# Semaphore declarations regrouped, and the vector engine's final divide, residual and statistics sequence of the sparse path reordered

A Trainium2 kernel in raw Bass, reviewed for correctness before it was run.

## The reference

~~~python
import numpy as np
import jax
import jax.numpy as jnp
def _softmax(x, axis=-1):
    return jax.nn.softmax(x, axis=axis)
def _gelu(x):
    return jax.nn.gelu(x, approximate=True)
def _silu(x):
    return jax.nn.silu(x)
def _sigmoid(x):
    return jax.nn.sigmoid(x)
def _layernorm(x, axis=-1, eps=1e-05):
    m = jnp.mean(x, axis=axis, keepdims=True)
    v = jnp.var(x, axis=axis, keepdims=True)
    return (x - m) / jnp.sqrt(v + eps)
def _scatter_add(tgt, idx, src, axis=0):
    return tgt.at[idx].add(src)
def _segment_sum(src, seg, n):
    return jax.ops.segment_sum(src, seg, n)
kernel_name = 'mk_adj_resnorm_d2_adj_r2_8bcbf5'
def setup_inputs(seed: int=0):
    np.random.seed(seed)
    _w = jnp.asarray
    def _rec_inputs():
        import jax
        import jax.numpy as jnp
        _gk = jax.random.key(seed)
        x = -0.003407 + 1.001 * jax.random.normal(jax.random.fold_in(_gk, 1), (512, 128), jnp.float32)
        _w = (1.0 + jnp.arange(512, dtype=jnp.float32)) ** (-0.5)
        _w = _w / _w.mean()
        _pij = jnp.clip(0.00390625 * _w[:, None] * _w[None, :], 0.0, 1.0)
        _a = jax.random.uniform(jax.random.fold_in(_gk, 2), (512, 512)) < _pij
        adj = _a.astype(jnp.int32)
        return (x, adj)
    x, adj = _rec_inputs()
    def _L0_gnn_setup():
        import jax, jax.numpy as jnp
        import numpy as np
        N = 512
        H = 128
        key = jax.random.key(seed)
        k1, k2, k3, k4, k5, k6, k7 = jax.random.split(key, 7)
        s = 1.0 / np.sqrt(H)
        node_features = jax.random.normal(k1, (N, H), dtype=jnp.float32)
        adjacency_matrix = jax.random.randint(k2, (N, N), 0, 2, dtype=jnp.int32)
        edge_table = jax.random.normal(k3, (N * N, H), dtype=jnp.float32)
        w_ih = jax.random.uniform(k4, (3 * H, H), minval=-s, maxval=s, dtype=jnp.float32)
        w_hh = jax.random.uniform(k5, (3 * H, H), minval=-s, maxval=s, dtype=jnp.float32)
        b_ih = jax.random.uniform(k6, (3 * H,), minval=-s, maxval=s, dtype=jnp.float32)
        b_hh = jax.random.uniform(k7, (3 * H,), minval=-s, maxval=s, dtype=jnp.float32)
        return {'node_features': node_features, 'adjacency_matrix': adjacency_matrix, 'edge_table': edge_table, 'w_ih': w_ih, 'w_hh': w_hh, 'b_ih': b_ih, 'b_hh': b_hh}
    _L0_gnn_all = _L0_gnn_setup()
    _L0_gnn_in = {k: v for k, v in _L0_gnn_all.items() if k in ('edge_table', 'w_ih', 'w_hh', 'b_ih', 'b_hh')}
    del _L0_gnn_all
    def _L1_gnn_setup():
        import jax, jax.numpy as jnp
        import numpy as np
        NUM_NODES = 3072
        INPUT_DIM = 128
        OUTPUT_DIM = 128
        NUM_HEADS = 4
        HEAD_DIM = OUTPUT_DIM // NUM_HEADS
        NEG_INF = -9000000000000000.0
        key = jax.random.key(seed)
        k_x, k_adj, k_W, k_a = jax.random.split(key, 4)
        x = jax.random.normal(k_x, (NUM_NODES, INPUT_DIM), dtype=jnp.float32)
        adj = jax.random.randint(k_adj, (NUM_NODES, NUM_NODES), 0, 2, dtype=jnp.int32)
        W = jax.random.uniform(k_W, (NUM_HEADS, INPUT_DIM, HEAD_DIM), dtype=jnp.float32, minval=-1.0, maxval=1.0) * np.sqrt(6.0 / INPUT_DIM)
        a = jax.random.uniform(k_a, (NUM_HEADS, 2 * HEAD_DIM, 1), dtype=jnp.float32, minval=-1.0, maxval=1.0) * np.sqrt(6.0 / (2 * HEAD_DIM))
        return {'x': x, 'adj': adj, 'W': W, 'a': a}
    _L1_gnn_all = _L1_gnn_setup()
    _L1_gnn_in = {k: v for k, v in _L1_gnn_all.items() if k in ('W', 'a')}
    del _L1_gnn_all
    return {'x': x, 'adj': adj, 'L0_gnn_edge_table': _L0_gnn_in['edge_table'], 'L0_gnn_w_ih': _L0_gnn_in['w_ih'], 'L0_gnn_w_hh': _L0_gnn_in['w_hh'], 'L0_gnn_b_ih': _L0_gnn_in['b_ih'], 'L0_gnn_b_hh': _L0_gnn_in['b_hh'], 'L1_gnn_W': _L1_gnn_in['W'], 'L1_gnn_a': _L1_gnn_in['a']}
def reference(x, adj, L0_gnn_edge_table, L0_gnn_w_ih, L0_gnn_w_hh, L0_gnn_b_ih, L0_gnn_b_hh, L1_gnn_W, L1_gnn_a):
    import jax
    import jax.numpy as jnp
    def _L0_gnn_ref(node_features, adjacency_matrix, edge_table, w_ih, w_hh, b_ih, b_hh):
        import jax, jax.numpy as jnp
        import numpy as np
        N = 512
        H = 128
        n, h = node_features.shape
        T = edge_table.reshape(n, n, h)
        adj = adjacency_matrix.astype(node_features.dtype)
        agg = jnp.einsum('ij,jh,ijh->ih', adj, node_features, T)
        gi = agg @ w_ih.T + b_ih
        gh = node_features @ w_hh.T + b_hh
        ir, iz, in_ = jnp.split(gi, 3, axis=-1)
        hr, hz, hn = jnp.split(gh, 3, axis=-1)
        r = jax.nn.sigmoid(ir + hr)
        z = jax.nn.sigmoid(iz + hz)
        nn_ = jnp.tanh(in_ + r * hn)
        return (1.0 - z) * nn_ + z * node_features
    def _L1_gnn_ref(x, adj, W, a):
        import jax, jax.numpy as jnp
        import numpy as np
        NUM_NODES = 3072
        INPUT_DIM = 128
        OUTPUT_DIM = 128
        NUM_HEADS = 4
        HEAD_DIM = OUTPUT_DIM // NUM_HEADS
        NEG_INF = -9000000000000000.0
        H, Din, d = W.shape
        N = x.shape[0]
        h = jnp.einsum('ni,hid->hnd', x, W)
        a_dst = a[:, :d, 0]
        a_src = a[:, d:, 0]
        s_dst = jnp.einsum('hnd,hd->hn', h, a_dst)
        s_src = jnp.einsum('hnd,hd->hn', h, a_src)
        energy = jax.nn.leaky_relu(s_src[:, :, None] + s_dst[:, None, :], negative_slope=0.2)
        energy = jnp.where(adj[None] > 0, energy, NEG_INF)
        attention = jax.nn.softmax(energy, axis=-1)
        h_prime = jnp.einsum('hij,hjd->hid', attention, h)
        return jnp.reshape(h_prime, (N, H * d))
    x = _layernorm(x + _L0_gnn_ref(x, adj, L0_gnn_edge_table, L0_gnn_w_ih, L0_gnn_w_hh, L0_gnn_b_ih, L0_gnn_b_hh), axis=-1)
    x = _layernorm(x + _L1_gnn_ref(x, adj, L1_gnn_W, L1_gnn_a), axis=-1)
    return x
_drawn_inputs = setup_inputs
def setup_inputs(seed=0):
    import zlib
    import numpy as np
    out = dict(_drawn_inputs(seed))
    spreads = {}
    factors = {'L0_gnn_b_ih': 2.838, 'L0_gnn_b_hh': 4.706}
    for name, (base, spread) in spreads.items():
        noise = np.random.default_rng([zlib.crc32(name.encode()), seed]).standard_normal(out[name].shape)
        drawn = base * np.exp(spread * noise) if base else spread * noise
        out[name] = jnp.asarray(drawn.astype(out[name].dtype))
    for name, factor in factors.items():
        out[name] = (out[name] * factor).astype(out[name].dtype)
    return out
~~~

## The kernel before

This version passed the check below.

Parts that the change does not touch are left out, as marked.

~~~python
from contextlib import ExitStack
import concourse.bass as bass
from concourse import mybir
F32 = mybir.dt.float32
F16 = mybir.dt.float16
BF16 = mybir.dt.bfloat16
U32 = mybir.dt.uint32
I32 = mybir.dt.int32
ALU = mybir.AluOpType
ACT = mybir.ActivationFunctionType
P = 128
EPS = 1e-5
SLOPE = 0.2
NEG = -1e30
POS_MAX = 2040.0
AX = mybir.AxisListType.X
def build_gnn(nc, x, adj, edge_table, w_ih, w_hh, b_ih, b_hh, w_gat, a_gat, out):
    N, H = x.shape
    Q = N // P
    NH, _, D = w_gat.shape
    G = 4
    NBUF = 2
    NC = 9
    B = 3
    CPE = 5
    NB = NC // B
    S = NC * P
    BROWS = 96
    BS = B * P
    NGROUP = N // G
    AHEAD = 2
    assert H == P and NH * D == H and Q == 4
    with ExitStack() as ctx:
        def sb(name, shape, dt=F32):
            return ctx.enter_context(nc.sbuf_tensor(name, shape, dt))
        def ps(name, shape, dt=F32):
            return ctx.enter_context(nc.psum_tensor(name, shape, dt))
        def sem(name):
            return ctx.enter_context(nc.semaphore(name))
# ... lines 40 to 136 left out
        g_t = sb("g_t", [P, Q, H])
        g_t2 = sb("g_t2", [P, Q, H])
        st6 = sb("st6", [P, Q, 2, 6])
        mv = sb("mv", [P, Q, 2])
        epsv = sb("epsv", [P, Q])
        mhalf = sb("mhalf", [P, Q])
        rstd = sb("rstd", [P, Q])
        x1 = sb("x1", [P, Q, H])
        x1T = sb("x1T", [P, Q, P])
        x1T_il = x1T[:].rearrange("h t p -> h (t p)").rearrange("h (s q) -> h q s", q=Q)
        h3 = sb("h3", [P, 3, Q, H], BF16)
        hres = y
        h_sb = g_t
        u_sb = sb("u_sb", [P, Q, 2 * NH])
        vm = T_buf[:].rearrange("p b g f -> p (b g f)")[:, 0:NH * N].rearrange("p (n j) -> p n j", n=NH)
        vmax = sb("vmax", [P, NH])
        m1 = sb("m1", [P, NH])
        nmax = sb("nmax", [P, NH])
        e_sb = T_buf[:].rearrange("p b g f -> p (b g f)")[:, NH * N:2 * NH * N].rearrange("p (n j) -> p n j", n=NH)
        p_sb = prod[:].rearrange("p b g f -> p (b g f)")[:, 0:NH * N].rearrange("p (n j) -> p n j", n=NH)
        rsum = sb("rsum", [P, NH])
        rinv = sb("rinv", [P, NH])
        pT = prod[:].rearrange("p b g f -> p (b g f)")[:, NH * N:2 * NH * N].rearrange("p (n q i) -> p n q i", n=NH, q=Q)
        hp = g_t2
        out_sb = g_n
        ps_gate = [ps(f"ps_gate{k}", [P, Q, H]) for k in range(4)]
        ps_v = ps_gate
        ps_t = [ps(f"ps_t{k}", [P, 4, P]) for k in range(2)]
        ps_a = ps("ps_a", [P, Q, P])
        ps_b = ps("ps_b", [P, 512])
        sel_bank = [ps_t[k][:].rearrange("p q i -> p (q i)") for k in range(2)]
        xg_bank = [ps_a[:].rearrange("p q i -> p (q i)"), sel_bank[0]]
        rrow_bank = sel_bank + [xg_bank[0]]
        proj_bank = [t.rearrange("p q f -> p (q f)")[:, 0:2 * (H + 2 * NH)].rearrange("p (q f) -> p q f", q=2)
                     for t in (ps_a[:], ps_gate[1][:])]
        agg_bank = ps_b[:]
        z_bank = ps_gate[0][:].rearrange("p q h -> p (q h)")
        mean_bank = ps_b[0:1, 0:H]
        zT_bank = [ps_b[:], ps_a[:].rearrange("p q i -> p (q i)"), ps_gate[1][:].rearrange("p q h -> p (q h)")]
        hg_bank = [ps_gate[2][:].rearrange("p q h -> p (q h)"), ps_gate[3][:].rearrange("p q h -> p (q h)"),
                   ps_gate[1][:].rearrange("p q h -> p (q h)")]
        num_bank = [ps_t[k][:].rearrange("p q i -> p (q i)")[:, 0:2 * (H + NH)].rearrange("p (q f) -> p q f", q=2)
                    for k in range(2)]
        row_bank = ps_gate[3][:].rearrange("p q h -> p (q h)")
        ps_ab = [ps_a[:].rearrange("p q i -> p (q i)"), ps_b[:]]
        s_x = sem("s_x"); s_xi = sem("s_xi"); s_adj = [sem(f"s_adj{q}") for q in range(Q)]; s_w = sem("s_w"); s_bias = sem("s_bias"); s_ac = sem("s_ac")
        s_T = [sem(f"s_T{b}") for b in range(NBUF)]
        s_const = sem("s_const"); s_bz = sem("s_bz"); s_bsum = sem("s_bsum"); s_bhi = sem("s_bhi"); s_bres = sem("s_bres"); s_bmid = sem("s_bmid"); s_bias3 = sem("s_bias3"); s_abd = sem("s_abd")
        s_wide = sem("s_wide"); s_wa = sem("s_wa"); s_wacp = sem("s_wacp")
        s_adjf = sem("s_adjf"); s_neg = sem("s_neg")
        s_tp = sem("s_tp"); s_tc = sem("s_tc")
        s_prod = sem("s_prod"); s_acol = sem("s_acol"); s_agg = sem("s_agg"); s_aggc = sem("s_aggc")
        s_gate = sem("s_gate"); s_rz = sem("s_rz"); s_dv = sem("s_dv"); s_nn = sem("s_nn"); s_npre = sem("s_npre")
        s_var = sem("s_var"); s_rstd = sem("s_rstd"); s_x1 = sem("s_x1")
        s_h = sem("s_h"); s_hc = sem("s_hc"); s_v = sem("s_v")
        s_e = sem("s_e"); s_p = sem("s_p"); s_pt = sem("s_pt"); s_ptc = sem("s_ptc"); s_att = sem("s_att")
        s_slot = sem("s_slot"); s_whh = sem("s_whh"); s_sidx = sem("s_sidx"); s_xs = [sem(f"s_xs{c}") for c in range(NC)]; s_h3 = sem("s_h3"); s_hres = sem("s_hres"); s_hnc = sem("s_hnc"); s_basec = sem("s_basec"); s_adjTp = sem("s_adjTp"); s_adjT = sem("s_adjT"); s_x1T = sem("s_x1T"); s_uc = sem("s_uc"); s_ri = sem("s_ri"); s_iota = sem("s_iota"); s_c16 = sem("s_c16"); s_x3 = sem("s_x3"); s_scan = sem("s_scan"); s_sq = sem("s_sq")
        s_sum = sem("s_sum"); s_base = sem("s_base"); s_tot = sem("s_tot"); s_flag = sem("s_flag"); s_pos = sem("s_pos")
        s_hn = sem("s_hn"); s_row = sem("s_row"); s_sel = sem("s_sel"); s_cnt = sem("s_cnt"); s_idx = sem("s_idx")
        s_cast = sem("s_cast"); s_jr = sem("s_jr"); s_jrc = sem("s_jrc"); s_col = sem("s_col"); s_c32 = sem("s_c32")
        s_rr = sem("s_rr"); s_rrc = sem("s_rrc"); s_xg = sem("s_xg"); s_xgc = sem("s_xgc")
        s_edge = [sem(f"s_edge{c}") for c in range(NC)]
        s_ep = sem("s_ep"); s_rT = sem("s_rT"); s_aggs = sem("s_aggs"); s_aggT = sem("s_aggT")
        s_emp = sem("s_emp"); s_er = sem("s_er"); s_erc = sem("s_erc"); s_new = sem("s_new")
        s_uv3 = sem("s_uv3"); s_z = sem("s_z"); s_zs = sem("s_zs"); s_zT = sem("s_zT"); s_zm = sem("s_zm"); s_mT = sem("s_mT")
        s_hg = sem("s_hg"); s_mean = sem("s_mean"); s_meanc = sem("s_meanc"); s_ze = sem("s_ze"); s_pe = sem("s_pe")
        s_vals = sem("s_vals"); s_num = sem("s_num"); s_ds = sem("s_ds"); s_dd = sem("s_dd"); s_pl = sem("s_pl")
        s_il = sem("s_il"); s_rnum = sem("s_rnum"); s_v3 = sem("s_v3"); s_vhi = sem("s_vhi"); s_vres = sem("s_vres"); s_vmid = sem("s_vmid"); s_o = sem("s_o"); s_out = sem("s_out")
        x_v = x.rearrange("(p q) h -> p q h", q=Q)
        out_v = out.rearrange("(t p) h -> p t h", p=P)
        adj_v = adj.rearrange("(p q) j -> p q j", q=Q)
        T_v = edge_table.rearrange("(i p q) h -> i p (q h)", p=P, q=Q)
        block = ctx.enter_context(nc.Block())
        def batch(b):
            return slice(b * BS, (b + 1) * BS)
        @block.sync
        def _(sp):
            for q in range(Q):
                sp.dma_start(adj_i[:, q], adj_v[:, q]).then_inc(s_adj[q], 16)
            sp.dma_start(x_sb[:], x.rearrange("(t p) h -> p t h", p=P)).then_inc(s_x, 16)
            sp.dma_start(whh_sb[:], w_hh.rearrange("(g p) h -> p g h", p=P)).then_inc(s_whh, 16)
            sp.dma_start(wih_sb[:], w_ih.rearrange("(g p) h -> p g h", p=P)).then_inc(s_w, 16)
            sp.dma_start(wcat[:, 0:H].rearrange("p (n d) -> p n d", n=NH), w_gat.rearrange("n p d -> p n d"))\
                .then_inc(s_w, 16)
            sp.dma_start(x_il[:], x_v).then_inc(s_xi, 16)
            with nc.allow_non_contiguous_dma(reason="256 attention weights"):
                for n in range(NH):
                    sp.dma_start(a_col[n * D:(n + 1) * D, :],
                                 a_gat[n, :, 0].rearrange("(k d) -> d k", k=2)).then_inc(s_ac, 16)
            sp.wait_ge(s_flag, 1)
            sparse = sp.value_load(flag[0:1, 0:1], min_val=0, max_val=1)
            with sp.If(sparse == 0):
                for b in range(NBUF):
                    sp.dma_start(T_buf[:, b], T_v[b * G:(b + 1) * G].rearrange("i p f -> p i f")).then_inc(s_T[b], 16)
                with sp.Fori(0, NGROUP // NBUF - 1) as it:
                    for b in range(NBUF):
                        sp.wait_ge(s_prod, it * NBUF + b + 1)
                        src = T_v[bass.ds((it * NBUF + b + NBUF) * G, G)].rearrange("i p f -> p i f")
                        sp.dma_start(T_buf[:, b], src).then_inc(s_T[b], 16)
            for k in range(2):
                sp.wait_ge(s_o, 2 * k + 2)
                sp.dma_start(out_v[:, 2 * k:2 * k + 2], out_sb[:, 2 * k:2 * k + 2]).then_inc(s_out, 16)
            sp.wait_ge(s_out, 32)
        @block.gpsimd
        def _(pool):
            nc.gpsimd.memset(ident[:], 0.0).then_inc(s_const, 1)
            nc.gpsimd.memset(headmask[:], 1.0).then_inc(s_const, 1)
            nc.gpsimd.memset(upper16[:], 0.0).then_inc(s_const, 1)
            nc.gpsimd.iota(iota_s[:], [[1, S]], base=0, channel_multiplier=0,
                           allow_small_or_imprecise_dtypes=True).then_inc(s_iota, 1)
            nc.gpsimd.iota(node_id[:], [[1, Q]], base=0, channel_multiplier=Q,
                           allow_small_or_imprecise_dtypes=True).then_inc(s_iota, 1)
            nc.gpsimd.iota(slot_id[:], [[P, NC]], base=0, channel_multiplier=1,
                           allow_small_or_imprecise_dtypes=True).then_inc(s_iota, 1)
            pool.wait_ge(s_const, 3)
            nc.gpsimd.affine_select(out=ident[:], in_=ident[:], compare_op=ALU.not_equal, fill=1.0, base=0,
                                    pattern=[[-1, P]], channel_multiplier=1).then_inc(s_const, 1)
            nc.gpsimd.affine_select(out=headmask[:], in_=headmask[:], compare_op=ALU.is_ge, fill=0.0, base=0,
                                    pattern=[[-D, NH]], channel_multiplier=1).then_inc(s_const, 1)
            nc.gpsimd.affine_select(out=upper16[:], in_=upper16[:], compare_op=ALU.is_ge, fill=1.0, base=0,
                                    pattern=[[-1, P]], channel_multiplier=1).then_inc(s_const, 1)
            pool.wait_ge(s_const, 6)
            nc.gpsimd.affine_select(out=headmask[:], in_=headmask[:], compare_op=ALU.is_ge, fill=0.0, base=D - 1,
                                    pattern=[[D, NH]], channel_multiplier=-1).then_inc(s_const, 1)
            pool.wait_ge(s_bias, 48)
            nc.gpsimd.tensor_tensor(bias4[:, 0:2], bias4[:, 0:2], bias_hh[:], ALU.add).then_inc(s_bsum, 1)
            pool.wait_ge(s_bhi, 1)
            nc.gpsimd.tensor_tensor(bias_lo[:], bias4[:], bias3[:], ALU.subtract).then_inc(s_bres, 1)
            pool.wait_ge(s_bres, 1)
            pool.wait_ge(s_xi, 16)
            nc.gpsimd.tensor_copy(x3[:, 0], x_il[:]).then_inc(s_x3, 1)
            pool.wait_ge(s_x3, 1)
            pool.wait_ge(s_bmid, 2)
            nc.gpsimd.tensor_tensor(bias3[64:96], bias_lo[64:96], bias_mid[64:96], ALU.subtract).then_inc(s_bias3, 1)
            pool.wait_ge(s_bias3, 1)
            nc.gpsimd.tensor_tensor(xres[:], x_il[:], x3[:, 0], ALU.subtract).then_inc(s_x3, 1)
            pool.wait_ge(s_x3, 2)
            nc.gpsimd.tensor_copy(x3[:, 1], xres[:]).then_inc(s_x3, 1)
            pool.wait_ge(s_x3, 3)
            nc.gpsimd.tensor_tensor(x3[:, 2], xres[:], x3[:, 1], ALU.subtract).then_inc(s_x3, 1)
            for b in range(NB):
                pool.wait_ge(s_idx, b + 1)
                for c in range(b * B, (b + 1) * B):
                    nc.gpsimd.indirect_dma_start(
                        out=edge[:, c], out_offset=None, in_=edge_table,
                        in_offset=bass.IndirectOffsetOnAxis(ap=eidx[:, c:c + 1], axis=0)).then_inc(s_edge[c], 16)
                if (b + 1) * B > CPE:
                    pool.wait_ge(s_sidx, b - CPE // B + 1)
                    for c in range(max(b * B, CPE), (b + 1) * B):
                        nc.gpsimd.indirect_dma_start(
                            out=xg[:, c], out_offset=None, in_=x,
                            in_offset=bass.IndirectOffsetOnAxis(ap=sidx[:, c:c + 1], axis=0)).then_inc(s_xs[c], 16)
            pool.wait_ge(s_flag, 1)
            sparse = pool.value_load(flag[0:1, 0:1], min_val=0, max_val=1)
            with pool.If(sparse == 0):
                pool.wait_ge(s_adjT, Q)
                with pool.Fori(0, NGROUP // 2) as it:
                    for par in range(2):
                        pool.wait_ge(s_agg, it * 2 + AHEAD)
                        src = adjT.rearrange("p j (q i) -> p j q i", q=Q)[:, :, :, bass.ds(it * 2 + par, 1)]
                        nc.gpsimd.tensor_copy(acol[:, par].unsqueeze(3), src).then_inc(s_acol, 1)
            for k in range(2):
                pool.wait_ge(s_var, k + 1)
                nc.gpsimd.tensor_tensor(rstd[:], epsv[:], mhalf[:], ALU.pow).then_inc(s_rstd, 1)
        @block.scalar
        def _(act):
            act.wait_ge(s_bz, 3)
            with nc.allow_non_contiguous_dma(reason="biases, three times"):
                act.dma_start(bias4[0:BROWS:32, 0:3], b_ih.rearrange("(a g h) -> a g h", a=1, g=3).broadcast_to([3, 3, H]))\
                    .then_inc(s_bias, 16)
                act.dma_start(bias_hh[0:BROWS:32], b_hh[0:2 * H].rearrange("(a g h) -> a g h", a=1, g=2)
                              .broadcast_to([3, 2, H])).then_inc(s_bias, 16)
                act.dma_start(bias4[0:BROWS:32, 3], b_hh[2 * H:3 * H].rearrange("(a h) -> a h", a=1)
                              .broadcast_to([3, H])).then_inc(s_bias, 16)
            nc.scalar.activation(warm[:], warm[:], ACT.Tanh)
            for q in range(Q):
                act.wait_ge(s_adj[q], 16)
            nc.scalar.activation(negm, adj_i[:], ACT.Square, accum_out=sums[:, 0:1]).then_inc(s_sq, 1)
            act.wait_ge(s_bsum, 1)
            nc.scalar.copy(bias3[:], bias4[:]).then_inc(s_bhi, 1)
            act.wait_ge(s_tp, 1)
            nc.scalar.copy(xT[:], ps_t[0][:]).then_inc(s_tc, 1)
            act.wait_ge(s_tp, 2)
            nc.scalar.copy(wT[:, 4:7], ps_t[1][:, 0:3]).then_inc(s_tc, 1)
            act.wait_ge(s_bres, 1)
            nc.scalar.copy(bias_mid[64:96], bias_lo[64:96]).then_inc(s_bmid, 1)
            nc.scalar.copy(bias3[32:64], bias_lo[32:64]).then_inc(s_bmid, 1)
            act.wait_ge(s_slot, 1)
            def count(b):
                for c in range(b * B, (b + 1) * B):
                    act.wait_ge(s_sel, c + 1)
                    nc.scalar.activation(sgn[:, c % 2, 0:N - 1], sel_bank[c % 2][:, 0:N - 1], ACT.Sign, scale=-1.0,
                                         bias=slot_half[:, c:c + 1], accum_out=cnt[:, c:c + 1])
                    nc.scalar.copy(row1[:, c:c + 1], sel_bank[c % 2][:, N - 1:N]).then_inc(s_cnt, 1)
            def keep_jrow(b):
                act.wait_ge(s_jr, b + 1)
                nc.scalar.copy(jrow[:, batch(b)], row_bank[:, 0:BS]).then_inc(s_jrc, 1)
            def keep_xg(b):
                act.wait_ge(s_xg, b + 1)
                n = min(B, CPE - b * B)
                nc.scalar.copy(xg[:, b * B:b * B + n].rearrange("p c h -> p (c h)"), xg_bank[b][:, 0:n * P])\
                    .then_inc(s_xgc, 1)
            count(0)
            act.wait_ge(s_hn, 1)
            nc.scalar.copy(hn_sb[:], ps_gate[3][:]).then_inc(s_hnc, 1)
            count(1)
            keep_jrow(0)
            act.wait_ge(s_tp, 3)
            nc.scalar.copy(wT[:, 0:4], ps_a[:]).then_inc(s_tc, 1)
            count(2)
            act.wait_ge(s_wa, 1)
            nc.scalar.copy(wa, ps_b[:, 0:2 * NH]).then_inc(s_wacp, 1)
            keep_jrow(1)
            keep_xg(0)
            keep_xg(1)
            keep_jrow(2)
            act.wait_ge(s_aggs, 1)
            for k in range(2):
                nc.scalar.copy(aggT[:, 2 * k:2 * k + 2].rearrange("h t p -> h (t p)"),
                               agg_bank[:, 2 * k * P:(2 * k + 2) * P]).then_inc(s_aggT, 1)
            sparse = act.value_load(flag[0:1, 0:1], min_val=0, max_val=1)
            with act.If(sparse == 0):
                act.wait_ge(s_rnum, NC)
                for j in range(Q):
                    act.wait_ge(s_adjTp, j + 1)
                    nc.scalar.copy(adjT[:, j], ps_t[j % 2][:].rearrange("p q i -> p (q i)")).then_inc(s_adjT, 1)
                nc.scalar.copy(aggT[:, Q - 1, 0:1], ident[:, 0:1]).then_inc(s_aggc, AHEAD)
                with act.Fori(0, NGROUP // 2) as it:
                    for par in range(2):
                        act.wait_ge(s_agg, it * 2 + par + 1 + AHEAD)
                        dst = aggT[:].rearrange("h t p -> h (t p)")[:, bass.ds((it * 2 + par) * G, G)]
                        nc.scalar.copy(dst, ps_ab[par][:, 0:G]).then_inc(s_aggc, 1)
            act.wait_ge(s_gate, 1)
            nc.scalar.activation(g_r[:], ps_gate[0][:], ACT.Tanh, scale=0.5).then_inc(s_rz, 1)
            act.wait_ge(s_gate, 3)
            nc.scalar.activation(g_z[:], ps_gate[1][:], ACT.Tanh, scale=0.5).then_inc(s_rz, 1)
            act.wait_ge(s_npre, 1)
            nc.scalar.activation(g_n[:], g_n[:], ACT.Tanh).then_inc(s_nn, 1)
            for b in range(NB):
                act.wait_ge(s_rr, b + 1)
                nc.scalar.copy(rrow[:, 1 + b * BS:1 + (b + 1) * BS], rrow_bank[b][0:NH, 0:BS]).then_inc(s_rrc, 1)
            act.wait_ge(s_er, 1)
            nc.scalar.copy(erow[:].rearrange("a q p -> a (q p)"), row_bank[0:1, :]).then_inc(s_erc, 1)
            act.wait_ge(s_h, 1)
            nc.scalar.activation(x1T[:], ps_t[0][:], ACT.Identity, accum_out=x1sum[:]).then_inc(s_x1T, 1)
            with act.If(sparse == 0):
                act.wait_ge(s_uc, 1)
                for k in range(2):
                    t = nc.scalar.copy(h_sb[:, 2 * k:2 * k + 2], proj_bank[k][:, :, 0:H])
                t.then_inc(s_hc, 1)
                with act.Fori(0, Q) as t:
                    for n in range(NH):
# ... lines 389 to 391 left out
            with act.Else():
                act.wait_ge(s_mean, 1)
                nc.scalar.mul(meanrow[:, 0:H], mean_bank, 1.0 / N).then_inc(s_meanc, 1)
                act.wait_ge(s_uc, 1)
                for k in range(2):
                    t = nc.scalar.copy(h3[:, 0, 2 * k:2 * k + 2], proj_bank[k][:, :, 0:H])
                t.then_inc(s_h3, 1)
                act.wait_ge(s_hres, 1)
                nc.scalar.copy(h3[:, 1], hres[:]).then_inc(s_h3, 1)
                act.wait_ge(s_ze, 1)
                nc.scalar.activation(p_edge[:], z_sb[:], ACT.Exp).then_inc(s_pe, 1)
                for b in range(NB):
                    cs = slice(b * B, (b + 1) * B)
                    act.wait_ge(s_vals, b + 1)
                    nc.scalar.copy(vals3[:, 0, cs], vals[:, cs]).then_inc(s_vhi, 1)
                    act.wait_ge(s_vres, b + 1)
# ... lines 408 to 638 left out
        def _(dve):
# ... lines 640 to 698 left out
            def source_and_target(b):
# ... lines 700 to 703 left out
                if (b + 1) * B > CPE:
                    link(nc.vector.tensor_scalar(sidx_f[:, cs], cnt[:, cs], 0.5, (N - 1) / 2, ALU.mult, ALU.add))
                    nc.vector.tensor_scalar(sidx[:, cs], sidx_f[:, cs], 0.0, float(N - 1), ALU.max, ALU.min)\
                        .then_inc(s_sidx, 1)
                link(nc.vector.tensor_scalar(row0[:, cs], row1[:, cs], -1.0, None, ALU.add))
            def col_onehot(b):
                dve.wait_ge(s_jrc, b + 1)
                for q in range(Q):
                    t = nc.vector.tensor_scalar(colhot[:, q, batch(b)], jrow[:, batch(b)], node_id[:, q:q + 1], None,
                                                ALU.is_equal)
                t.then_inc(s_col, 1)
            def row_onehot_T(b):
                for c in range(b * B, (b + 1) * B):
                    nc.vector.tensor_scalar(rowhotT[:, c], iota_s[:, 0:N], row0[:, c:c + 1], None, ALU.is_equal)\
                        .then_inc(s_rT, 1)
            def products(b):
                if b * B < CPE:
                    dve.wait_ge(s_xgc, b + 1)
                for c in range(b * B, (b + 1) * B):
                    dve.wait_ge(s_edge[c], 16)
                    if c >= CPE:
                        dve.wait_ge(s_xs[c], 16)
                    nc.vector.tensor_tensor(eprod[:, c], edge[:, c], xg[:, c], ALU.mult).then_inc(s_ep, 1)
            row_onehot(B, 2 * B)
            edge_index(0)
            source_and_target(0)
            row_onehot(2 * B, NC)
            dve.wait_ge(s_tot, 1)
            link(nc.vector.tensor_copy(totals[:], ps_b[:, 0:2]))
            link(nc.vector.tensor_tensor(same[:], totals[:, 0:1], totals[:, 1:2], ALU.is_equal))
            nc.vector.scalar_tensor_tensor(flag[:], totals[:, 1:2], float(S), same[:], ALU.is_le, ALU.mult)\
                .then_inc(s_flag, 1)
            edge_index(1)
            source_and_target(1)
# ... lines 738 to 747 left out
            products(2)
            nc.vector.tensor_copy(iota_il[:], iota_s[:, 0:N].rearrange("s (p q) -> s q p", q=Q)).then_inc(s_il, 1)
            dve.wait_ge(s_il, 1)
            for c in range(NC):
                nc.vector.tensor_scalar(rowhot_num[:, c], iota_il[:],
                                        row0[:, c:c + 1], None, ALU.is_equal).then_inc(s_rnum, 1)
            nc.vector.tensor_scalar(x_half[:], x_sb[:], 0.5, None, ALU.mult)
            sparse = dve.value_load(flag[0:1, 0:1], min_val=0, max_val=1)
            with dve.If(sparse == 0):
                nc.vector.tensor_copy(adj_f, adj_i[:]).then_inc(s_adjf, 1)
                dve.wait_ge(s_wacp, 1)
                nc.vector.tensor_copy(wa_wide[:], wcat[:, H:H + NH].unsqueeze(2).broadcast_to([P, NH, P])).then_inc(s_wide, 1)
                nc.vector.tensor_scalar(negm.rearrange("p q (j s) -> p q j s", j=Q),
                                        adj_i[:].rearrange("p q (s j) -> p q j s", j=Q), 0.0, NEG, ALU.is_le, ALU.mult)\
                    .then_inc(s_neg, 1)
                dve.wait_ge(s_xi, 16)
                with dve.Fori(0, NGROUP // NBUF) as it:
                    for b in range(NBUF):
                        dve.wait_ge(s_T[b], it * 16 + 16)
                        dve.wait_ge(s_agg, it * NBUF + AHEAD)
                        xb = x_il[:].rearrange("p q h -> p (q h)").unsqueeze(1).broadcast_to([P, G, Q * H])
                        nc.vector.tensor_tensor(prod[:, b % 2], T_buf[:, b], xb, ALU.mult).then_inc(s_prod, 1)
            dve.wait_ge(s_rz, 1)
            link(nc.vector.scalar_tensor_tensor(g_t[:], g_r[:], 1.0, hn_sb[:], ALU.add, ALU.mult))
            dve.wait_ge(s_gate, 2)
            nc.vector.scalar_tensor_tensor(g_n[:], g_t[:], 0.5, ps_gate[2][:], ALU.mult, ALU.add).then_inc(s_npre, 1)
            dve.wait_ge(s_rz, 2)
            nc.vector.scalar_tensor_tensor(g_t2[:], g_z[:], 3.0, x_half[:], ALU.add, ALU.mult)
            dve.wait_ge(s_nn, 1)
            link(nc.vector.scalar_tensor_tensor(y[:], g_z[:], 1.0, g_n[:], ALU.subtract, ALU.mult))
            link(nc.vector.scalar_tensor_tensor(y[:], y[:], -0.5, g_t2[:], ALU.mult, ALU.add))
            def statistics(src, half, count):
                for q in range(Q):
                    for f in range(half, half + count):
                        t = nc.vector.bn_stats(st6[:, q, f], src[:, q, f * H // 2:(f + 1) * H // 2])
                return t
            def normalise(src, dst, done, k, link):
                for q in range(Q):
                    t = nc.vector.bn_aggr(mv[:, q], st6[:, q])
                link(t)
                nc.vector.tensor_scalar(epsv[:], mv[:, :, 1], EPS, None, ALU.add).then_inc(s_var, 1)
                dve.wait_ge(s_rstd, k)
                for q in range(Q):
                    nc.vector.tensor_scalar(dst[:, q], src[:, q], mv[:, q, 0:1], rstd[:, q:q + 1],
                                            ALU.subtract, ALU.mult).then_inc(done, 1)
            def residual(q, count):
                tiles = slice(q, q + count)
                return nc.vector.tensor_tensor(y[:].rearrange("p n (q d) -> p n q d", q=Q)[:, :, tiles],
# ... lines 796 to 798 left out
            normalise(y, x1, s_x1, 1, link)
            dve.wait_ge(s_rrc, NB)
            link(nc.vector.tensor_tensor(newrow[:], rrow[:, 1:S + 2], rrow[:, 0:S + 1], ALU.not_equal))
            nc.vector.tensor_scalar(newrow[:], newrow[:], NEG, None, ALU.mult).then_inc(s_new, 1)
            def keep_uv():
                dve.wait_ge(s_h, 2)
                for k in range(2):
                    t = nc.vector.tensor_copy(u_sb[:, 2 * k:2 * k + 2], proj_bank[k][:, :, H:H + 2 * NH])
                t.then_inc(s_uc, 1)
                dve.wait_ge(s_uc, 1)
            steps = [0]
            def slink(ins):
                steps[0] += 1
                ins.then_inc(s_ds, 1)
                dve.wait_ge(s_ds, steps[0])
            with dve.If(sparse == 0):
                keep_uv()
                dve.wait_ge(s_v, 1)
                with dve.Fori(0, Q) as t:
                    at = [0]
                    per = 5 + NH
                    def tlink(ins):
                        at[0] += 1
                        ins.then_inc(s_dd, 1)
                        dve.wait_ge(s_dd, t * per + at[0])
                    u_t = u_sb[:, bass.ds(t, 1), NH:2 * NH].rearrange("p a n -> p (a n)")
                    for n in range(NH):
# ... lines 826 to 840 left out
                    dve.wait_ge(s_p, t * NH + NH)
                    nc.vector.reciprocal(rinv[:], rsum[:]).then_inc(s_ri, 1)
                    dve.wait_ge(s_ri, t + 1)
                    dve.wait_ge(s_att, t + 1)
                    tlink(nc.vector.tensor_tensor(hp[:, bass.ds(t, 1)].rearrange("p a (n d) -> p (a n) d", n=NH),
# ... lines 846 to 850 left out
            with dve.Else():
# ... lines 852 to 855 left out
                slink(nc.vector.tensor_tensor(uv3[:, :, :, 1], u_sb[:], uv3[:, :, :, 0], ALU.subtract))
                nc.vector.tensor_tensor(uv3[:, :, :, 2], uvres[:], uv3[:, :, :, 1], ALU.subtract).then_inc(s_uv3, 1)
                dve.wait_ge(s_h3, 1)
                for k in range(2):
                    t = nc.vector.tensor_tensor(hres[:, 2 * k:2 * k + 2], proj_bank[k][:, :, 0:H],
                                                h3[:, 0, 2 * k:2 * k + 2], ALU.subtract)
                t.then_inc(s_hres, 1)
                dve.wait_ge(s_h3, 2)
                nc.vector.tensor_tensor(h3[:, 2], hres[:], h3[:, 1], ALU.subtract).then_inc(s_h3, 1)
                dve.wait_ge(s_z, 1)
                slink(nc.vector.tensor_reduce(z_sb[:], z_bank[:, 0:NC * 3 * NH].rearrange("p (c n k) -> p c n k", c=NC, n=NH),
                                              AX, ALU.add))
                nc.vector.scalar_tensor_tensor(z2[:], z_sb[:], SLOPE, z_sb[:], ALU.mult, ALU.max).then_inc(s_zs, 1)
                for b in range(NB):
                    dve.wait_ge(s_zT, b + 1)
                    first = 0.0 if b == 0 else zmax_f[:, b * BS - 1:b * BS]
                    slink(nc.vector.tensor_tensor_scan(zmax_f[:, batch(b)], newrow[:, batch(b)], zT_bank[b][0:NH, 0:BS],
                                                       first, ALU.add, ALU.max))
                nc.vector.tensor_tensor_scan(zmax[:, ::-1], newrow[:, S:0:-1], zmax_f[:, ::-1],
                                             0.0, ALU.add, ALU.max).then_inc(s_zm, 1)
                dve.wait_ge(s_mT, 1)
                nc.vector.tensor_tensor(z_sb[:], z2[:], z_bank[:, 0:NC * NH].rearrange("p (c n) -> p c n", c=NC),
                                        ALU.subtract).then_inc(s_ze, 1)
                dve.wait_ge(s_pe, 1)
                def weigh(b):
                    cs = slice(b * B, (b + 1) * B)
                    nc.vector.tensor_copy(vals[:, cs, H:H + NH], p_edge[:, cs])
                    dve.wait_ge(s_hg, b + 1)
                    nc.vector.tensor_tensor(vals[:, cs, 0:H].rearrange("p c (n d) -> p c n d", n=NH),
                                            hg_bank[b][:, 0:BS].rearrange("p (c n d) -> p c n d", c=B, n=NH),
                                            p_edge[:, cs].unsqueeze(3).broadcast_to([P, B, NH, D]), ALU.mult)\
                        .then_inc(s_vals, 1)
                def residue(b):
                    cs = slice(b * B, (b + 1) * B)
                    dve.wait_ge(s_vhi, b + 1)
                    nc.vector.tensor_tensor(vals[:, cs], vals[:, cs], vals3[:, 0, cs], ALU.subtract).then_inc(s_vres, 1)
                def last_part(b):
                    cs = slice(b * B, (b + 1) * B)
                    dve.wait_ge(s_vmid, b + 1)
                    nc.vector.tensor_tensor(vals3[:, 2, cs], vals[:, cs], vals3[:, 1, cs], ALU.subtract).then_inc(s_v3, 1)
                weigh(0)
                residue(0)
                weigh(1)
                last_part(0)
                residue(1)
                last_part(1)
                weigh(2)
                residue(2)
                last_part(2)
                for k in range(2):
                    dve.wait_ge(s_num, k + 1)
                    slink(nc.vector.reciprocal(dinv[:, 2 * k:2 * k + 2], num_bank[k][:, :, H:H + NH]))
                    slink(nc.vector.tensor_tensor(hp[:, 2 * k:2 * k + 2].rearrange("p q (n d) -> p q n d", n=NH),
                                                  num_bank[k][:, :, 0:H].rearrange("p q (n d) -> p q n d", n=NH),
                                                  dinv[:, 2 * k:2 * k + 2].unsqueeze(3).broadcast_to([P, 2, NH, D]),
                                                  ALU.mult))
                    slink(residual(2 * k, 2))
                    t = statistics(y, k, 1)
                slink(t)
                normalise(y, out_sb, s_o, 2, slink)
_INS = ["x", "adj", "L0_gnn_edge_table", "L0_gnn_w_ih", "L0_gnn_w_hh", "L0_gnn_b_ih", "L0_gnn_b_hh",
        "L1_gnn_W", "L1_gnn_a"]
def kernel(**inputs):
    import numpy as _np
    import concourse.bacc as _bacc
    from concourse import mybir as _mybir
    from concourse.bass_utils import run_bass_kernel_spmd as _run
    nc = _bacc.Bacc("TRN2", target_bir_lowering=False, num_devices=1)
    arrays, args = {}, []
    for name in _INS:
        a = _np.ascontiguousarray(inputs[name])
        arrays[f"in_{name}"] = a
        args.append(nc.dram_tensor(f"in_{name}", a.shape, _mybir.dt.from_np(a.dtype), kind="ExternalInput").ap())
    out = nc.dram_tensor("out_0", inputs["x"].shape, F32, kind="ExternalOutput").ap()
    build_gnn(nc, *args, out)
    r = _run(nc, [arrays], core_ids=[0])
    return r.results[0]["out_0"]
~~~

## The change

The semaphore list is rewritten in order of use, with names that are no longer needed dropped and `s_rcp` added. In the sparse branch, the closing loop over the two halves of the attention output is unrolled. The second half's reciprocal is issued before the first half's `bn_stats`, so its latency hides behind independent statistics work. One full stall on the vector engine is saved, and the arithmetic does not change.

~~~diff
--- before.py
+++ after.py
@@ -178,31 +178,38 @@
         num_bank = [ps_t[k][:].rearrange("p q i -> p (q i)")[:, 0:2 * (H + NH)].rearrange("p (q f) -> p q f", q=2)
                     for k in range(2)]
         row_bank = ps_gate[3][:].rearrange("p q h -> p (q h)")
         ps_ab = [ps_a[:].rearrange("p q i -> p (q i)"), ps_b[:]]
-        s_x = sem("s_x"); s_xi = sem("s_xi"); s_adj = [sem(f"s_adj{q}") for q in range(Q)]; s_w = sem("s_w"); s_bias = sem("s_bias"); s_ac = sem("s_ac")
-        s_T = [sem(f"s_T{b}") for b in range(NBUF)]
-        s_const = sem("s_const"); s_bz = sem("s_bz"); s_bsum = sem("s_bsum"); s_bhi = sem("s_bhi"); s_bres = sem("s_bres"); s_bmid = sem("s_bmid"); s_bias3 = sem("s_bias3"); s_abd = sem("s_abd")
-        s_wide = sem("s_wide"); s_wa = sem("s_wa"); s_wacp = sem("s_wacp")
-        s_adjf = sem("s_adjf"); s_neg = sem("s_neg")
-        s_tp = sem("s_tp"); s_tc = sem("s_tc")
-        s_prod = sem("s_prod"); s_acol = sem("s_acol"); s_agg = sem("s_agg"); s_aggc = sem("s_aggc")
-        s_gate = sem("s_gate"); s_rz = sem("s_rz"); s_dv = sem("s_dv"); s_nn = sem("s_nn"); s_npre = sem("s_npre")
-        s_var = sem("s_var"); s_rstd = sem("s_rstd"); s_x1 = sem("s_x1")
-        s_h = sem("s_h"); s_hc = sem("s_hc"); s_v = sem("s_v")
+        s_x = sem("s_x"); s_xi = sem("s_xi"); s_adj = [sem(f"s_adj{q}") for q in range(Q)]; s_w = sem("s_w")
+        s_whh = sem("s_whh"); s_bias = sem("s_bias"); s_ac = sem("s_ac")
+        s_bz = sem("s_bz"); s_c16 = sem("s_c16"); s_iota = sem("s_iota"); s_const = sem("s_const")
+        s_slot = sem("s_slot"); s_il = sem("s_il"); s_bsum = sem("s_bsum"); s_bhi = sem("s_bhi")
+        s_bres = sem("s_bres"); s_bmid = sem("s_bmid"); s_bias3 = sem("s_bias3"); s_x3 = sem("s_x3")
+        s_abd = sem("s_abd"); s_wa = sem("s_wa"); s_wacp = sem("s_wacp")
+        s_tp = sem("s_tp"); s_tc = sem("s_tc"); s_er = sem("s_er"); s_erc = sem("s_erc")
+        s_sum = sem("s_sum"); s_sq = sem("s_sq"); s_base = sem("s_base"); s_basec = sem("s_basec")
+        s_tot = sem("s_tot"); s_flag = sem("s_flag"); s_emp = sem("s_emp")
+        s_row = sem("s_row"); s_pos = sem("s_pos"); s_sel = sem("s_sel"); s_cnt = sem("s_cnt"); s_idx = sem("s_idx")
+        s_sidx = sem("s_sidx"); s_cast = sem("s_cast"); s_rT = sem("s_rT"); s_rnum = sem("s_rnum")
+        s_jr = sem("s_jr"); s_jrc = sem("s_jrc"); s_rr = sem("s_rr"); s_rrc = sem("s_rrc"); s_col = sem("s_col")
+        s_new = sem("s_new")
+        s_edge = [sem(f"s_edge{c}") for c in range(NC)]; s_xs = [sem(f"s_xs{c}") for c in range(NC)]
+        s_xg = sem("s_xg"); s_xgc = sem("s_xgc"); s_ep = sem("s_ep"); s_aggs = sem("s_aggs"); s_aggT = sem("s_aggT")
+        s_hn = sem("s_hn"); s_hnc = sem("s_hnc"); s_gate = sem("s_gate"); s_rz = sem("s_rz"); s_npre = sem("s_npre")
+        s_nn = sem("s_nn"); s_var = sem("s_var"); s_rstd = sem("s_rstd"); s_x1 = sem("s_x1"); s_o = sem("s_o")
+        s_h = sem("s_h"); s_x1T = sem("s_x1T"); s_uc = sem("s_uc"); s_uv3 = sem("s_uv3"); s_h3 = sem("s_h3")
+        s_hres = sem("s_hres"); s_mean = sem("s_mean"); s_meanc = sem("s_meanc")
+        s_z = sem("s_z"); s_zs = sem("s_zs"); s_zT = sem("s_zT"); s_zm = sem("s_zm"); s_mT = sem("s_mT")
+        s_ze = sem("s_ze"); s_pe = sem("s_pe"); s_hg = sem("s_hg"); s_vals = sem("s_vals"); s_vhi = sem("s_vhi")
+        s_vres = sem("s_vres"); s_vmid = sem("s_vmid"); s_v3 = sem("s_v3"); s_num = sem("s_num")
+        s_rcp = sem("s_rcp")
+        s_T = [sem(f"s_T{b}") for b in range(NBUF)]; s_adjf = sem("s_adjf"); s_adjTp = sem("s_adjTp")
+        s_adjT = sem("s_adjT"); s_prod = sem("s_prod"); s_acol = sem("s_acol"); s_agg = sem("s_agg")
+        s_aggc = sem("s_aggc"); s_wide = sem("s_wide"); s_neg = sem("s_neg"); s_hc = sem("s_hc"); s_v = sem("s_v")
         s_e = sem("s_e"); s_p = sem("s_p"); s_pt = sem("s_pt"); s_ptc = sem("s_ptc"); s_att = sem("s_att")
-        s_slot = sem("s_slot"); s_whh = sem("s_whh"); s_sidx = sem("s_sidx"); s_xs = [sem(f"s_xs{c}") for c in range(NC)]; s_h3 = sem("s_h3"); s_hres = sem("s_hres"); s_hnc = sem("s_hnc"); s_basec = sem("s_basec"); s_adjTp = sem("s_adjTp"); s_adjT = sem("s_adjT"); s_x1T = sem("s_x1T"); s_uc = sem("s_uc"); s_ri = sem("s_ri"); s_iota = sem("s_iota"); s_c16 = sem("s_c16"); s_x3 = sem("s_x3"); s_scan = sem("s_scan"); s_sq = sem("s_sq")
-        s_sum = sem("s_sum"); s_base = sem("s_base"); s_tot = sem("s_tot"); s_flag = sem("s_flag"); s_pos = sem("s_pos")
-        s_hn = sem("s_hn"); s_row = sem("s_row"); s_sel = sem("s_sel"); s_cnt = sem("s_cnt"); s_idx = sem("s_idx")
-        s_cast = sem("s_cast"); s_jr = sem("s_jr"); s_jrc = sem("s_jrc"); s_col = sem("s_col"); s_c32 = sem("s_c32")
-        s_rr = sem("s_rr"); s_rrc = sem("s_rrc"); s_xg = sem("s_xg"); s_xgc = sem("s_xgc")
-        s_edge = [sem(f"s_edge{c}") for c in range(NC)]
-        s_ep = sem("s_ep"); s_rT = sem("s_rT"); s_aggs = sem("s_aggs"); s_aggT = sem("s_aggT")
-        s_emp = sem("s_emp"); s_er = sem("s_er"); s_erc = sem("s_erc"); s_new = sem("s_new")
-        s_uv3 = sem("s_uv3"); s_z = sem("s_z"); s_zs = sem("s_zs"); s_zT = sem("s_zT"); s_zm = sem("s_zm"); s_mT = sem("s_mT")
-        s_hg = sem("s_hg"); s_mean = sem("s_mean"); s_meanc = sem("s_meanc"); s_ze = sem("s_ze"); s_pe = sem("s_pe")
-        s_vals = sem("s_vals"); s_num = sem("s_num"); s_ds = sem("s_ds"); s_dd = sem("s_dd"); s_pl = sem("s_pl")
-        s_il = sem("s_il"); s_rnum = sem("s_rnum"); s_v3 = sem("s_v3"); s_vhi = sem("s_vhi"); s_vres = sem("s_vres"); s_vmid = sem("s_vmid"); s_o = sem("s_o"); s_out = sem("s_out")
+        s_ri = sem("s_ri")
+        s_dv = sem("s_dv"); s_ds = sem("s_ds"); s_dd = sem("s_dd")
+        s_out = sem("s_out")
         x_v = x.rearrange("(p q) h -> p q h", q=Q)
         out_v = out.rearrange("(t p) h -> p t h", p=P)
         adj_v = adj.rearrange("(p q) j -> p q j", q=Q)
         T_v = edge_table.rearrange("(i p q) h -> i p (q h)", p=P, q=Q)
@@ -901,18 +908,25 @@
                 last_part(1)
                 weigh(2)
                 residue(2)
                 last_part(2)
-                for k in range(2):
+                def reciprocals(k):
                     dve.wait_ge(s_num, k + 1)
-                    slink(nc.vector.reciprocal(dinv[:, 2 * k:2 * k + 2], num_bank[k][:, :, H:H + NH]))
-                    slink(nc.vector.tensor_tensor(hp[:, 2 * k:2 * k + 2].rearrange("p q (n d) -> p q n d", n=NH),
-                                                  num_bank[k][:, :, 0:H].rearrange("p q (n d) -> p q n d", n=NH),
-                                                  dinv[:, 2 * k:2 * k + 2].unsqueeze(3).broadcast_to([P, 2, NH, D]),
-                                                  ALU.mult))
-                    slink(residual(2 * k, 2))
-                    t = statistics(y, k, 1)
-                slink(t)
+                    return nc.vector.reciprocal(dinv[:, 2 * k:2 * k + 2], num_bank[k][:, :, H:H + NH])
+                def divide(k):
+                    return nc.vector.tensor_tensor(hp[:, 2 * k:2 * k + 2].rearrange("p q (n d) -> p q n d", n=NH),
+                                                   num_bank[k][:, :, 0:H].rearrange("p q (n d) -> p q n d", n=NH),
+                                                   dinv[:, 2 * k:2 * k + 2].unsqueeze(3).broadcast_to([P, 2, NH, D]),
+                                                   ALU.mult)
+                slink(reciprocals(0))
+                slink(divide(0))
+                slink(residual(0, 2))
+                reciprocals(1).then_inc(s_rcp, 1)
+                statistics(y, 0, 1)
+                dve.wait_ge(s_rcp, 1)
+                slink(divide(1))
+                slink(residual(2, 2))
+                slink(statistics(y, 1, 1))
                 normalise(y, out_sb, s_o, 2, slink)
 _INS = ["x", "adj", "L0_gnn_edge_table", "L0_gnn_w_ih", "L0_gnn_w_hh", "L0_gnn_b_ih", "L0_gnn_b_hh",
         "L1_gnn_W", "L1_gnn_a"]
 def kernel(**inputs):
~~~

## The check

The check is the build for the chip, then a run in the instruction-level simulator with its race detector on. The run must end, and the outputs must be finite and agree with the reference within bounds. The ways it can end:

A. it passes
B. a data race: two accesses to the same memory (SBUF, PSUM or DRAM) that nothing orders, a PSUM bank conflict among them
C. a semaphore race: a wait that different increments can meet, or an increment or clear that is not ordered with a wait and can change what the wait sees
D. deadlock or hang: instructions wait on each other for ever, whether the build finds the cycle, the simulator stops, or the run times out
E. NaN or inf turns up in an output or on the way
F. wrong values: finite, but they differ from the reference by more than the check allows
G. a read of memory that was never written or still holds another tile's data, or an access out of bounds
H. the build refuses the kernel: no space, an operand or instruction that the hardware rules do not allow, or a check of the builder such as low-precision accumulation
I. the chip stops the program with an error

## The review, before the run

**Order of the new tail, vector engine only.** The sequence is reciprocal 0, divide 0, residual 0, reciprocal 1, statistics 0, divide 1, residual 1, statistics 1, normalise.

- `dinv[:, 0:2]`: written by `slink(reciprocals(0))`, whose wait precedes divide 0. Safe.
- `hp[:, 0:2]`: written by `slink(divide(0))` and waited on before `slink(residual(0, 2))`. Safe.
- `y`, first half: `residual(0, 2)` writes `(q d)` columns for q = 0..1, which are columns 0..63 of each row tile. `statistics(y, 0, 1)` reads `f * H // 2:(f + 1) * H // 2` with f = 0, the same columns. The `slink` on the residual orders them, and reciprocal 1 in between does not weaken that wait.
- `dinv[:, 2:4]`: this read-after-write no longer goes through `slink`. It is covered by `reciprocals(1).then_inc(s_rcp, 1)` and `dve.wait_ge(s_rcp, 1)`, which comes after the four `bn_stats` and before divide 1. The ordering does not rely on in-order issue, which the Trainium skill's VectorE page says does not by itself make such a read safe.
- Statistics 0 against divide 1: statistics 0 carries no semaphore. It reads `y` columns 0..63 and writes `st6[:, q, 0]`. Divide 1 reads `num_bank[1]` and `dinv[:, 2:4]` and writes `hp[:, 2:4]`, which is `g_t2`. `y`, `st6` and `g_t2` are not shared, so overlap is harmless.
- Statistics 0 against residual 1: residual 1 writes `y` columns 64..127, disjoint from the reads, and the wait on divide 1 stands between them.
- `st6` into `bn_aggr`: both halves precede `slink(statistics(y, 1, 1))`, which increments on the last `bn_stats`. Relying on the last instruction of a run is what the passing version did.

**PSUM.** `num_bank[0]` and `num_bank[1]` lie in `ps_t[0]` and `ps_t[1]`, separate tensors in separate banks. Each reciprocal waits for `s_num` at k + 1, as before. Divide 1 follows reciprocal 1 and inherits the wait for 2. Each divide has one PSUM input, the other being `dinv` in SBUF.

**Counts.** `s_rcp` gets one increment and one wait of 1, both in the same `Else` and outside any loop. `slink` numbers itself through `steps[0]`. The tail now has six links before `normalise` instead of seven, and the later waits shift with the Python counter. `s_var`, `s_rstd` and `s_o` are untouched, so Pool's second `pow` and the two output stores see the same counts.

**Deadlock.** The wait for `s_num >= 2` now precedes statistics 0. Those statistics signal nobody, so PE's second numerator cannot depend on them.

**Dense branch.** It does not use `s_rcp`, and its code is unchanged.

**Semaphore list.** The two lists differ by `s_scan`, `s_c32` and `s_pl` removed and `s_rcp` added, a net of two fewer. Every semaphore used in the shown code is still declared, and no name appears twice. Numbering carries no meaning here. The shown Pool block does not use `s_pl`, and the shown scans go through `slink` rather than `s_scan`.

**Numerics.** Operations, operands and dtypes are the same, and each half's statistics still land in their own slot.

**Least trusted place.** The three dropped names could still be used in the omitted parts of the vector, scalar or tensor blocks. Such a use would raise a NameError while building. The regrouped list keeps names used only in omitted code, such as `s_cast`, `s_emp` and `s_abd`, which suggests unused names were picked out deliberately.

Chances: A 94%, B 2%, C 0.5%, D 0.5%, E 0.3%, F 0.7%, G 0.5%, H 1.3%, I 0.2%.

Forecast: A

## The result

The version passed the check.

## Which parts matter

Each of these was run through the same check:

- the change without its part at lines 905 to 914 (from `for k in range(2):`) of the kernel before: passed the check

## Why

The changed arithmetic is the same list of operations, and each operand of the new order has a wait or disjoint storage behind it.

**Second reciprocal.** It was the one link taken out of the `slink` chain. `reciprocals(1).then_inc(s_rcp, 1)` and `dve.wait_ge(s_rcp, 1)` replace it: one increment, one wait, both in the same `Else` and outside any loop. Divide 1 reads `dinv[:, 2:4]` only after that wait.

- Without the increment, the wait would never be met.
- If it were counted on `s_ds` without raising `steps[0]`, the wait after divide 1 would be one too low. Residual 1 could then start before `hp[:, 2:4]` had landed.

Both slips are not run.

**The remaining chain.** The old tail had 2 × 3 + 1 = 7 links. The new one has six: reciprocal 0, divide 0, residual 0, divide 1, residual 1 and statistics 1. `slink` takes its wait value from `steps[0]` while the code is built, so the one link inside `normalise` shifts with it.

**First-half statistics.** `statistics(y, 0, 1)` comes after `slink(residual(0, 2))` and reads columns 0..63 of `y`. The second residual writes columns 64..127, because `tiles` covers 2 of 4 groups of 32. Each half writes its own `st6[:, q, f]`.

These four `bn_stats` signal nothing themselves. `slink(statistics(y, 1, 1))` is the wait before `bn_aggr`, as in the old version. Issuing them before the wait on residual 0 would have let them read unfinished data; this is not run.

**PSUM.** Reciprocal 1 waits for `s_num` at 2, and divide 1 follows it on the same engine. The two halves use the separate tensors `ps_t[0]` and `ps_t[1]`. The wait for 2 now stands ahead of statistics 0, but statistics 0 increments no semaphore, so no other engine can be waiting on it.

**Semaphore list.** `s_scan`, `s_c32` and `s_pl` go and `s_rcp` comes. A use of a dropped name in the code left out would have stopped the build. The run of the change without its tail part carries the new list with the old loop, and it passed. The full version passed too. The two parts are therefore sound separately in one direction: the list does not need the new tail.

**Not settled.** No run shows the new tail with the old list, which would also lack `s_rcp`. The reference draws about 0.00390625 × 512 × 512 = 1024 edges against `S` = 1152, so the sparse branch very probably ran. No output printed above says so, and the dense branch was then only built. The gain in time is not measured. Statistics 0 now sits behind the wait for the second numerator, so it could even start later than before when PE is slow.

## On a chip

For `dinv`, `hp` and `y` the new tail leans on semaphores rather than on issue order, and the Trainium skill's VectorE page says that issue order alone does not protect a same-engine read-after-write. The first-half `bn_stats` carry no increment of their own; they are covered by the waits on later instructions of the same engine, namely divide 1, residual 1 and the last `bn_stats` of the second half. The code of the passing version also gave them no increment of their own, and no chip run is shown. Whether the reorder saves time on a chip also rests on nothing shown.

## The review in hindsight

The forecast was right. The deciding step was following `dinv[:, 2:4]` out of the `slink` chain and finding its replacement in `s_rcp`, together with the column split that makes statistics 0 independent of residual 1. The count of six links against seven is correct.

The place of least trust was the dropped names. That was a reasonable choice, since the omitted blocks could have used them, and the run with only the new list closes it.

Two statements are loose, without harm. "the shown scans go through `slink`" holds for the forward scans; the backward scan into `zmax` signals `s_zm` instead. The remark that "`y`, `st6` and `g_t2` are not shared" is true among the three, but passes over `hres = y`. The shown readers of `hres` are ScalarE's copy into `h3[:, 1]` and the vector engine's own subtraction into `h3[:, 2]`. `dve.wait_ge(s_h3, 2)` follows the copy, and both come long before the tail.

## What to carry to other kernels

When an instruction is taken out of a chain that counts its own links, check that its own increment and wait, a wait on a later compute instruction of the same engine, or an explicit drain stands before its result is used, and that the chain's counter is not fed by it. When independent work is moved into the gap, compare its reads and writes with those of the instructions it may now overlap, by column in SBUF and, against other engines, by bank and quadrant in PSUM, and look up every alias of the buffers. When declarations are pruned, compare the old and new lists as sets; any use in code that is not shown needs a build to settle.
